# Whole fused kernel in raw Bass with hand-written semaphores: input rotation, two time-mix layers, per-category linear map, top-1 routing through a DRAM slot table, and the pipelined expert feed-forward

A Trainium2 kernel in raw Bass, reviewed for correctness before it was run.

## The reference

~~~python
import numpy as np
import jax
import jax.numpy as jnp
def _softmax(x, axis=-1):
    return jax.nn.softmax(x, axis=axis)
def _gelu(x):
    return jax.nn.gelu(x, approximate=True)
def _silu(x):
    return jax.nn.silu(x)
def _sigmoid(x):
    return jax.nn.sigmoid(x)
def _layernorm(x, axis=-1, eps=1e-05):
    m = jnp.mean(x, axis=axis, keepdims=True)
    v = jnp.var(x, axis=axis, keepdims=True)
    return (x - m) / jnp.sqrt(v + eps)
def _scatter_add(tgt, idx, src, axis=0):
    return tgt.at[idx].add(src)
def _segment_sum(src, seg, n):
    return jax.ops.segment_sum(src, seg, n)
kernel_name = 'mk_adaln_attn_ffn_d1_seqx_r8_ce030b'
def setup_inputs(seed: int=0):
    np.random.seed(seed)
    _w = jnp.asarray
    def _rec_inputs():
        import jax
        import jax.numpy as jnp
        _rk = jax.random.key(seed)
        x = -0.000125 + 0.9999 * jax.random.normal(jax.random.fold_in(_rk, 1), (8, 256, 128), jnp.float32)
        _lenS = 256 - jax.random.randint(jax.random.fold_in(_rk, 7), (8,), 0, max(1, 256 // 4) + 1, jnp.int32)
        _lenS2 = 256 - jax.random.randint(jax.random.fold_in(_rk, 8), (8,), 0, max(1, 256 // 4) + 1, jnp.int32)
        condB_deltat = jax.random.uniform(jax.random.fold_in(_rk, 11), (8,), jnp.float32, 0.0, 1.99976)
        itok_B_0_15 = jax.random.randint(jax.random.fold_in(_rk, 12), (8,), 0, 16, jnp.int32)
        return (x, condB_deltat, itok_B_0_15)
    x, condB_deltat, itok_B_0_15 = _rec_inputs()
    def _L0_cond_setup():
        import jax, jax.numpy as jnp
        import numpy as np
        B, F, T = (32, 64, 128)
        key = jax.random.key(seed)
        k1, k2, k3, k4 = jax.random.split(key, 4)
        x = jax.random.normal(k1, (B, 2 * F, T), dtype=jnp.float32)
        delta_t = jax.random.uniform(k2, (B,), dtype=jnp.float32, minval=0.5, maxval=2.0)
        amplitudes = jax.random.uniform(k3, (F,), dtype=jnp.float32, minval=0.7, maxval=1.3)
        frequencies = jax.random.uniform(k4, (F,), dtype=jnp.float32, minval=0.0, maxval=2.0 * np.pi)
        return {'x': x, 'delta_t': delta_t, 'amplitudes': amplitudes, 'frequencies': frequencies}
    _L0_cond_all = _L0_cond_setup()
    _L0_cond_in = {k: v for k, v in _L0_cond_all.items() if k in ('amplitudes', 'frequencies')}
    del _L0_cond_all
    def _L0_attn_setup():
        import jax, jax.numpy as jnp
        import numpy as np
        DECAY = 0.95
        EPS = 1e-05
        B, T, D, L = (4, 512, 128, 2)
        def _layer_norm(x, w, b):
            mu = jnp.mean(x, axis=-1, keepdims=True)
            var = jnp.mean(jnp.square(x - mu), axis=-1, keepdims=True)
            return (x - mu) * jax.lax.rsqrt(var + EPS) * w + b
        def _time_mix_layer(x, ln_w, ln_b, Wk, Wv, Wr, Wo):
            normed = _layer_norm(x, ln_w, ln_b)
            k = jnp.einsum('btd,ed->bte', normed, Wk)
            v = jnp.einsum('btd,ed->bte', normed, Wv)
            r = jax.nn.sigmoid(jnp.einsum('btd,ed->bte', normed, Wr))
            kv = k * v
            def step(state, kv_t):
                state = DECAY * state + (1.0 - DECAY) * kv_t
                return (state, state)
            init = jnp.zeros((x.shape[0], x.shape[2]), dtype=x.dtype)
            _, states = jax.lax.scan(step, init, jnp.swapaxes(kv, 0, 1))
            y = r * jnp.swapaxes(states, 0, 1)
            y = jnp.einsum('btd,ed->bte', y, Wo)
            return x + y
        key = jax.random.key(seed)
        ks = jax.random.split(key, 7)
        scale = 1.0 / np.sqrt(D)
        return {'h': jax.random.normal(ks[0], (B, T, D), dtype=jnp.float32), 'ln_w': jnp.ones((L, D), dtype=jnp.float32), 'ln_b': jnp.zeros((L, D), dtype=jnp.float32), 'Wk': jax.random.normal(ks[1], (L, D, D), dtype=jnp.float32) * scale, 'Wv': jax.random.normal(ks[2], (L, D, D), dtype=jnp.float32) * scale, 'Wr': jax.random.normal(ks[3], (L, D, D), dtype=jnp.float32) * scale, 'Wo': jax.random.normal(ks[4], (L, D, D), dtype=jnp.float32) * scale}
    _L0_attn_all = _L0_attn_setup()
    _L0_attn_in = {k: v for k, v in _L0_attn_all.items() if k in ('ln_w', 'ln_b', 'Wk', 'Wv', 'Wr', 'Wo')}
    del _L0_attn_all
    def _L0_cond2_setup():
        import jax, jax.numpy as jnp
        import numpy as np
        INPUT_DIM = 128
        OUTPUT_DIM = 128
        NUM_CATEGORIES = 16
        B, S = (32, 64)
        key = jax.random.key(seed)
        kx, kw, kb, ki = jax.random.split(key, 4)
        k = 1.0 / np.sqrt(INPUT_DIM)
        x = jax.random.normal(kx, (B, S, INPUT_DIM), dtype=jnp.float32)
        weight = jax.random.uniform(kw, (NUM_CATEGORIES, INPUT_DIM, OUTPUT_DIM), dtype=jnp.float32, minval=-k, maxval=k)
        bias = jax.random.uniform(kb, (NUM_CATEGORIES, OUTPUT_DIM), dtype=jnp.float32, minval=-k, maxval=k)
        emb_ids = jax.random.randint(ki, (B,), 0, NUM_CATEGORIES, dtype=jnp.int64)
        return {'x': x, 'emb_ids': emb_ids, 'weight': weight, 'bias': bias}
    _L0_cond2_all = _L0_cond2_setup()
    _L0_cond2_in = {k: v for k, v in _L0_cond2_all.items() if k in ('weight', 'bias')}
    del _L0_cond2_all
    def _L0_ffn_setup():
        import jax, jax.numpy as jnp
        import numpy as np
        B, S, M, E, DFF = (4, 256, 128, 8, 512)
        CAPACITY_FACTOR = 1.25
        def _top1_gate(tokens, wg, capacity):
            gates = jax.nn.softmax(tokens @ wg)
            expert_idx = jnp.argmax(gates, axis=-1)
            mask1 = jax.nn.one_hot(expert_idx, gates.shape[-1], dtype=gates.dtype)
            pos = jnp.sum(jnp.cumsum(mask1, axis=0) * mask1, axis=-1).astype(jnp.int32) - 1
            keep = (pos < capacity).astype(gates.dtype)
            mask1c = mask1 * keep[:, None]
            gates1 = jnp.sum(gates * mask1c, axis=-1)
            loc_oh = jax.nn.one_hot(pos, capacity, dtype=gates.dtype)
            combine = gates1[:, None, None] * mask1c[:, :, None] * loc_oh[:, None, :]
            dispatch = (combine > 0).astype(tokens.dtype)
            return (combine, dispatch)
        key = jax.random.key(seed)
        k = jax.random.split(key, 5)
        x = jax.random.normal(k[0], (B, S, M), dtype=jnp.float32)
        wg = jax.random.normal(k[1], (M, E), dtype=jnp.float32) * 0.02
        w1 = jax.random.normal(k[2], (E, M, DFF), dtype=jnp.float32) * 0.02
        b1 = jnp.zeros((E, DFF), dtype=jnp.float32)
        w2 = jax.random.normal(k[3], (E, DFF, M), dtype=jnp.float32) * 0.02
        b2 = jnp.zeros((E, M), dtype=jnp.float32)
        return {'x': x, 'wg': wg, 'w1': w1, 'b1': b1, 'w2': w2, 'b2': b2}
    _L0_ffn_all = _L0_ffn_setup()
    _L0_ffn_in = {k: v for k, v in _L0_ffn_all.items() if k in ('wg', 'w1', 'b1', 'w2', 'b2')}
    del _L0_ffn_all
    return {'x': x, 'condB_deltat': condB_deltat, 'itok_B_0_15': itok_B_0_15, 'L0_cond_amplitudes': _L0_cond_in['amplitudes'], 'L0_cond_frequencies': _L0_cond_in['frequencies'], 'L0_attn_ln_w': _L0_attn_in['ln_w'], 'L0_attn_ln_b': _L0_attn_in['ln_b'], 'L0_attn_Wk': _L0_attn_in['Wk'], 'L0_attn_Wv': _L0_attn_in['Wv'], 'L0_attn_Wr': _L0_attn_in['Wr'], 'L0_attn_Wo': _L0_attn_in['Wo'], 'L0_cond2_weight': _L0_cond2_in['weight'], 'L0_cond2_bias': _L0_cond2_in['bias'], 'L0_ffn_wg': _L0_ffn_in['wg'], 'L0_ffn_w1': _L0_ffn_in['w1'], 'L0_ffn_b1': _L0_ffn_in['b1'], 'L0_ffn_w2': _L0_ffn_in['w2'], 'L0_ffn_b2': _L0_ffn_in['b2']}
def reference(x, condB_deltat, itok_B_0_15, L0_cond_amplitudes, L0_cond_frequencies, L0_attn_ln_w, L0_attn_ln_b, L0_attn_Wk, L0_attn_Wv, L0_attn_Wr, L0_attn_Wo, L0_cond2_weight, L0_cond2_bias, L0_ffn_wg, L0_ffn_w1, L0_ffn_b1, L0_ffn_w2, L0_ffn_b2):
    import jax
    import jax.numpy as jnp
    def _L0_cond_ref(x, delta_t, amplitudes, frequencies):
        import jax, jax.numpy as jnp
        import numpy as np
        B, F, T = (32, 64, 128)
        Bn = x.shape[0]
        Fn = amplitudes.shape[0]
        a = amplitudes[None, :] ** delta_t[:, None]
        ang = frequencies[None, :] * delta_t[:, None]
        c = a * jnp.cos(ang)
        s = a * jnp.sin(ang)
        xr = x.reshape(Bn, Fn, 2, -1)
        x0, x1 = (xr[:, :, 0], xr[:, :, 1])
        out0 = c[..., None] * x0 - s[..., None] * x1
        out1 = s[..., None] * x0 + c[..., None] * x1
        return jnp.stack([out0, out1], axis=2).reshape(x.shape)
    def _L0_attn_ref(h, ln_w, ln_b, Wk, Wv, Wr, Wo):
        import jax, jax.numpy as jnp
        import numpy as np
        DECAY = 0.95
        EPS = 1e-05
        B, T, D, L = (4, 512, 128, 2)
        def _layer_norm(x, w, b):
            mu = jnp.mean(x, axis=-1, keepdims=True)
            var = jnp.mean(jnp.square(x - mu), axis=-1, keepdims=True)
            return (x - mu) * jax.lax.rsqrt(var + EPS) * w + b
        def _time_mix_layer(x, ln_w, ln_b, Wk, Wv, Wr, Wo):
            normed = _layer_norm(x, ln_w, ln_b)
            k = jnp.einsum('btd,ed->bte', normed, Wk)
            v = jnp.einsum('btd,ed->bte', normed, Wv)
            r = jax.nn.sigmoid(jnp.einsum('btd,ed->bte', normed, Wr))
            kv = k * v
            def step(state, kv_t):
                state = DECAY * state + (1.0 - DECAY) * kv_t
                return (state, state)
            init = jnp.zeros((x.shape[0], x.shape[2]), dtype=x.dtype)
            _, states = jax.lax.scan(step, init, jnp.swapaxes(kv, 0, 1))
            y = r * jnp.swapaxes(states, 0, 1)
            y = jnp.einsum('btd,ed->bte', y, Wo)
            return x + y
        out = h
        for i in range(Wk.shape[0]):
            out = _time_mix_layer(out, ln_w[i], ln_b[i], Wk[i], Wv[i], Wr[i], Wo[i])
        return out
    def _L0_cond2_ref(x, emb_ids, weight, bias):
        import jax, jax.numpy as jnp
        import numpy as np
        INPUT_DIM = 128
        OUTPUT_DIM = 128
        NUM_CATEGORIES = 16
        B, S = (32, 64)
        ids = emb_ids.reshape(-1).astype(jnp.int32)
        w = weight[ids]
        b = bias[ids]
        return jnp.einsum('bsi,bij->bsj', x, w) + b[:, None, :]
    def _L0_ffn_ref(x, wg, w1, b1, w2, b2):
        import jax, jax.numpy as jnp
        import numpy as np
        B, S, M, E, DFF = (4, 256, 128, 8, 512)
        CAPACITY_FACTOR = 1.25
        def _top1_gate(tokens, wg, capacity):
            gates = jax.nn.softmax(tokens @ wg)
            expert_idx = jnp.argmax(gates, axis=-1)
            mask1 = jax.nn.one_hot(expert_idx, gates.shape[-1], dtype=gates.dtype)
            pos = jnp.sum(jnp.cumsum(mask1, axis=0) * mask1, axis=-1).astype(jnp.int32) - 1
            keep = (pos < capacity).astype(gates.dtype)
            mask1c = mask1 * keep[:, None]
            gates1 = jnp.sum(gates * mask1c, axis=-1)
            loc_oh = jax.nn.one_hot(pos, capacity, dtype=gates.dtype)
            combine = gates1[:, None, None] * mask1c[:, :, None] * loc_oh[:, None, :]
            dispatch = (combine > 0).astype(tokens.dtype)
            return (combine, dispatch)
        d_model = x.shape[-1]
        tokens = x.reshape(-1, d_model)
        T = tokens.shape[0]
        num_experts = wg.shape[1]
        capacity = int(CAPACITY_FACTOR * T / num_experts)
        combine, dispatch = _top1_gate(tokens, wg, capacity)
        dispatched = jnp.einsum('sec,sm->ecm', dispatch, tokens)
        h = jax.nn.relu(jnp.einsum('ecm,emf->ecf', dispatched, w1) + b1[:, None, :])
        expert_out = jnp.einsum('ecf,efm->ecm', h, w2) + b2[:, None, :]
        combined = jnp.einsum('sec,ecm->sm', combine, expert_out)
        return combined.reshape(x.shape)
    x = x + _L0_attn_ref(_L0_cond_ref(x, condB_deltat, L0_cond_amplitudes, L0_cond_frequencies), L0_attn_ln_w, L0_attn_ln_b, L0_attn_Wk, L0_attn_Wv, L0_attn_Wr, L0_attn_Wo)
    x = x + _L0_ffn_ref(_L0_cond2_ref(x, itok_B_0_15, L0_cond2_weight, L0_cond2_bias), L0_ffn_wg, L0_ffn_w1, L0_ffn_b1, L0_ffn_w2, L0_ffn_b2)
    return x
_drawn_inputs = setup_inputs
def setup_inputs(seed=0):
    import zlib
    import numpy as np
    out = dict(_drawn_inputs(seed))
    spreads = {'L0_attn_ln_w': (1.0, 0.2),
     'L0_attn_ln_b': (0.0, 0.51),
     'L0_ffn_b1': (0.0, 0.8),
     'L0_ffn_b2': (0.0, 0.759)}
    factors = {'L0_cond2_weight': 4.462,
     'L0_cond2_bias': 8.0,
     'L0_ffn_wg': 4.47,
     'L0_ffn_w1': 8.0,
     'L0_ffn_w2': 6.937}
    for name, (base, spread) in spreads.items():
        noise = np.random.default_rng([zlib.crc32(name.encode()), seed]).standard_normal(out[name].shape)
        drawn = base * np.exp(spread * noise) if base else spread * noise
        out[name] = jnp.asarray(drawn.astype(out[name].dtype))
    for name, factor in factors.items():
        out[name] = (out[name] * factor).astype(out[name].dtype)
    return out
~~~

## The kernel

A first version; none has passed the check yet.

The kernel computes the full block on one core, with 2048 tokens in four groups of 512 and every dependency carried by an explicit semaphore. The rotation and two recurrent mixing layers run as an eight-step software pipeline over TensorE, ScalarE, VectorE and GpSimd. Each group is then mapped by its category matrices, one per batch, routed top-1 with capacity 320, and scattered as rows of activation, residual, gate and token id into a DRAM table. Expert pairs are read back, transposed, passed through both expert layers with PSUM banks in rotation, and scattered over an output that already holds the residual.

~~~python
from contextlib import ExitStack
import concourse.bass as bass
from concourse import mybir
ALU = mybir.AluOpType
ACT = mybir.ActivationFunctionType
AX_X = mybir.AxisListType.X
F32 = mybir.dt.float32
BF16 = mybir.dt.bfloat16
I32 = mybir.dt.int32
B, S, D = 8, 256, 128
J = 4
Q = 4
BT = B * S // Q
NL = 2
E, DFF = 8, 512
FC = DFF // D
NCAT = 16
NTOK = B * S
CAP = int(1.25 * NTOK / E)
SLOTS = E * CAP
PAIRS = E // 2
PC = 2 * CAP // 128
ROW = 2 * D + 2
GATE, TOK = 2 * D, 2 * D + 1
NOBODY = 1 << 20
DECAY = 0.95
EPS = 1e-5
NSTEP = Q * NL
P_LNW, P_LNB, P_B1, P_B2, P_BIAS = 0, NL, 2 * NL, 2 * NL + E * FC, 2 * NL + E * FC + E
NPAR = P_BIAS + NCAT
R_DT, R_AMP, R_FREQ = 0, Q, Q + 1
NROT = Q + 2
TWO_PI = 6.283185307179586
C1 = 6.28125
C2 = 0.0019340515136718750
C3 = TWO_PI - C1 - C2
PI_IN = 3.1415925
ROUND = 12582912.0
def build(nc, x, rot_par, itok, params, wqkv, w_cat, wg, w1, w2, out):
    ctx = ExitStack()
    with ctx:
        def sb(name, shape, dt=F32):
            return ctx.enter_context(nc.sbuf_tensor(name, shape, dt))
        def sem(name):
            return ctx.enter_context(nc.semaphore(name))
        slots = nc.dram_tensor("slots", (SLOTS + NTOK, ROW), F32).ap()
        xt = sb("xt", [128, Q, BT])
        rot = sb("rot", [128, NROT])
        par = sb("par", [128, NPAR])
        tok_id = sb("tok_id", [128, B], I32)
        wt = sb("wt", [128, NL, 4, D])
        wcat = sb("wcat", [128, B, D])
        wg_sb = sb("wg_sb", [128, E])
        w1_sb = sb("w1_sb", [128, E, DFF])
        w2_sb = sb("w2_sb", [128, E, FC, D])
        identf = sb("identf", [128, 128])
        before = sb("before", [128, 128], BF16)
        upto = sb("upto", [128, 128], BF16)
        onesb = sb("onesb", [128, 128], BF16)
        decay = sb("decay", [128, BT])
        empty = sb("empty", [128, ROW])
        mhalf = sb("mhalf", [128, J])
        rank = sb("rank", [128, J, E])
        ranki = sb("ranki", [128, J, E], I32)
        trashi = sb("trashi", [128, Q, J], I32)
        trash = sb("trash", [128, Q, J])
        cati = sb("cati", [128, B, NCAT], I32)
        catf = sb("catf", [128, B, NCAT])
        rowi = sb("rowi", [128, 1], I32)
        rowf = sb("rowf", [128, 1])
        idf = sb("idf", [128, B])
        wrow = sb("wrow", [128, B], I32)
        cat_hot = sb("cat_hot", [128, B, NCAT])
        cat_sel = sb("cat_sel", [128, B, NCAT])
        bias = sb("bias", [128, B])
        ang = sb("ang", [128, Q])
        turns = sb("turns", [128, 2, Q])
        red = sb("red", [128, 4, Q])
        sins = sb("sins", [128, 2, Q])
        cosr = sb("cosr", [128, 2, Q])
        amp = sb("amp", [128, Q])
        ac = sb("ac", [128, Q])
        asn = sb("asn", [128, Q])
        sx = sb("sx", [128, Q, BT])
        h = sb("h", [128, Q, J, D])
        xh = sb("xh", [128, Q, J, D])
        stats = sb("stats", [128, NSTEP, J, 6])
        mv = sb("mv", [128, NSTEP, J, 2])
        veps = sb("veps", [128, NSTEP, J])
        rstd = sb("rstd", [128, NSTEP, J])
        nrm = sb("nrm", [128, 2, J, D])
        xn = sb("xn", [128, 2, BT])
        vs = sb("vs", [128, 2, BT])
        th = sb("th", [128, 2, BT])
        kv = sb("kv", [128, 2, BT])
        st = sb("st", [128, 2, BT])
        y = sb("y", [128, 2, BT])
        x1t = sb("x1t", [128, 2, BT])
        yt = sb("yt", [128, 2, BT])
        rows = sb("rows", [128, Q, J, ROW])
        lmax = sb("lmax", [128, Q, J])
        ldif = sb("ldif", [128, Q, J, E])
        lexp = sb("lexp", [128, Q, J, E])
        lsum = sb("lsum", [128, Q, J])
        key = sb("key", [128, Q, J, E])
        kmax = sb("kmax", [128, Q, J])
        hot = sb("hot", [128, Q, J, E], BF16)
        cum = sb("cum", [128, Q, E])
        cumb = sb("cumb", [128, Q, E], BF16)
        hsum = sb("hsum", [128, Q, E])
        base = sb("base", [128, Q, J])
        sel = sb("sel", [128, Q, J, E])
        pos = sb("pos", [128, Q, J])
        ofs = sb("ofs", [128, Q, J])
        kept = sb("kept", [128, Q, J])
        slot = sb("slot", [128, Q, J], I32)
        got = sb("got", [128, PAIRS, PC, ROW])
        gt = sb("gt", [128, 2, 2 * CAP])
        hid = sb("hid", [128, 2, FC, CAP])
        ot = sb("ot", [128, 2, 2 * CAP])
        fin = sb("fin", [128, PAIRS, PC, D])
        bank = [ctx.enter_context(nc.psum_tensor(f"bank{i}", [128, 512], F32)) for i in range(8)]
        psT, psK, psV, psR, psO, psX, psY, psS = bank
        logits = psS[:, 0:J * E].rearrange("p (j e) -> p j e", j=J)
        before_ps = psS[:, 64:64 + J * E].rearrange("p (j e) -> p j e", j=J)
        x_in = [sem(f"x_in{q}") for q in range(Q)]
        rot_in, tok_in, par_in, wg_in = sem("rot_in"), sem("tok_in"), sem("par_in"), sem("wg_in")
        wt_in = [sem(f"wt_in{l}") for l in range(NL)]
        wcat_in = [sem(f"wcat_in{b}") for b in range(B)]
        w1_in = [sem(f"w1_in{i}") for i in range(PAIRS)]
        w2_in = [sem(f"w2_in{i}") for i in range(PAIRS)]
        slots_empty = sem("slots_empty")
        zeroed, ident_ok, tri_ok, consts_ok, iotas_ok = (sem("zeroed"), sem("ident_ok"), sem("tri_ok"),
                                                         sem("consts_ok"), sem("iotas_ok"))
        empty_ok, tables_ok, wrow_ok, bias_ok, cat_step = (sem("empty_ok"), sem("tables_ok"), sem("wrow_ok"),
                                                           sem("bias_ok"), sem("cat_step"))
        ang_step, angles_ok, sin_ok, cos_step, amp_ok, rot_ok = (sem("ang_step"), sem("angles_ok"), sem("sin_ok"),
                                                                 sem("cos_step"), sem("amp_ok"), sem("rot_ok"))
        sx_ok, h_ok = sem("sx_ok"), sem("h_ok")
        stat_step, mv_ok, veps_ok, rstd_ok, nrm_ok, tp_ok, xn_ok = (
            sem("stat_step"), sem("mv_ok"), sem("veps_ok"), sem("rstd_ok"), sem("nrm_ok"), sem("tp_ok"), sem("xn_ok"))
        v_mm, r_mm, k_mm, vs_ok, th_ok, kv_ok, st_ok, y_ok, wo_ok, res_ok, xh_ok = (
            sem("v_mm"), sem("r_mm"), sem("k_mm"), sem("vs_ok"), sem("th_ok"), sem("kv_ok"), sem("st_ok"),
            sem("y_ok"), sem("wo_ok"), sem("res_ok"), sem("xh_ok"))
        x1_tp, x1t_ok, lin_ok, yt_ok, yrow_tp, yrow_ok, logit_ok = (
            sem("x1_tp"), sem("x1t_ok"), sem("lin_ok"), sem("yt_ok"), sem("yrow_tp"), sem("yrow_ok"), sem("logit_ok"))
        lmax_ok, ldif_ok, lexp_ok, lsum_ok, gate_ok, key_ok, kmax_ok, hot_ok = (
            sem("lmax_ok"), sem("ldif_ok"), sem("lexp_ok"), sem("lsum_ok"), sem("gate_ok"), sem("key_ok"),
            sem("kmax_ok"), sem("hot_ok"))
        base_ok, hsum_ok, cum_ok, cumb_ok, before_ok, sel_ok, pos_ok, ofs_ok, kept_ok, slot_ok = (
            sem("base_ok"), sem("hsum_ok"), sem("cum_ok"), sem("cumb_ok"), sem("before_ok"), sem("sel_ok"),
            sem("pos_ok"), sem("ofs_ok"), sem("kept_ok"), sem("slot_ok"))
        scattered, out_first = sem("scattered"), sem("out_first")
        in_got = [sem(f"in_got{i}") for i in range(PAIRS)]
        rest_got = [sem(f"rest_got{i}") for i in range(PAIRS)]
        g_tp, gt_a, gt_v, hid_mm, hid_a, hid_v, out_mm, ot_ok, o_tp, fin_ok, out_done = (
            sem("g_tp"), sem("gt_a"), sem("gt_v"), sem("hid_mm"), sem("hid_a"), sem("hid_v"), sem("out_mm"),
            sem("ot_ok"), sem("o_tp"), sem("fin_ok"), sem("out_done"))
        x_q = x.rearrange("(q p) w -> q p w", q=Q)
        out_q = out.rearrange("(q p j) d -> q p j d", q=Q, j=J)
        slots_p = slots[0:SLOTS, :].rearrange("(i c p) w -> i p c w", c=PC, p=128)
        def hid_parts(e):
            return [FC * e + fc for fc in range(FC)]
        block = ctx.enter_context(nc.Block())
        @block.sync
        def _(sp):
            sp.dma_start(rot[:, :], rot_par).then_inc(rot_in, 16)
            sp.dma_start(xt[:, 0, :], x_q[0]).then_inc(x_in[0], 16)
            sp.dma_start(wt[:, 0, :, :], wqkv[:, 0, :, :]).then_inc(wt_in[0], 16)
            sp.dma_start(xt[:, 1, :], x_q[1]).then_inc(x_in[1], 16)
            sp.dma_start(xt[:, 2, :], x_q[2]).then_inc(x_in[2], 16)
            sp.dma_start(xt[:, 3, :], x_q[3]).then_inc(x_in[3], 16)
            sp.dma_start(wt[:, 1, :, :], wqkv[:, 1, :, :]).then_inc(wt_in[1], 16)
            sp.wait_ge(empty_ok, 2)
            for i in range(PAIRS):
                sp.dma_start(slots_p[i], empty[:, :].unsqueeze(1).to_broadcast([128, PC, ROW])
                             ).then_inc(slots_empty, 16)
            for i in range(PAIRS):
                sp.dma_start(w1_sb[:, 2 * i:2 * i + 2, :], w1[:, 2 * i:2 * i + 2, :]).then_inc(w1_in[i], 16)
                sp.dma_start(w2_sb[:, 2 * i:2 * i + 2, :, :], w2[:, 2 * i:2 * i + 2, :, :]).then_inc(w2_in[i], 16)
            for q in range(Q):
                sp.wait_ge(res_ok, Q + q + 1)
                sp.dma_start(out_q[q], rows[:, q, :, D:2 * D]).then_inc(out_first, 16)
            sp.wait_ge(scattered, 16 * Q * J)
            for i in range(PAIRS):
                sp.dma_start(got[:, i, :, 0:D], slots_p[i][:, :, 0:D]).then_inc(in_got[i], 16)
                sp.dma_start(got[:, i, :, D:ROW], slots_p[i][:, :, D:ROW]).then_inc(rest_got[i], 16)
        @block.gpsimd
        def _(pool):
            pool.iota(rowi[:, :], pattern=[[0, 1]], base=0, channel_multiplier=1).then_inc(iotas_ok, 1)
            pool.memset(mhalf[:, :], -0.5).then_inc(consts_ok, 1)
            pool.wait_ge(rot_in, 16)
            pool.tensor_tensor(amp[:, :], rot[:, R_AMP:R_AMP + 1].to_broadcast([128, Q]), rot[:, R_DT:R_DT + Q],
                               ALU.pow).then_inc(amp_ok, 1)
            pool.iota(cati[:, :, :], pattern=[[0, B], [1, NCAT]], base=0, channel_multiplier=0).then_inc(iotas_ok, 1)
            pool.iota(ranki[:, :, :], pattern=[[0, J], [-1, E]], base=E, channel_multiplier=0).then_inc(iotas_ok, 1)
            pool.iota(trashi[:, :, :], pattern=[[BT, Q], [1, J]], base=SLOTS, channel_multiplier=J
                      ).then_inc(iotas_ok, 1)
            pool.memset(identf[:, :], 0.0).then_inc(zeroed, 1)
            pool.wait_ge(zeroed, 1)
            pool.affine_select(out=identf[:, :], in_=identf[:, :], compare_op=ALU.not_equal, fill=1.0, base=0,
                               pattern=[[-1, 128]], channel_multiplier=1).then_inc(ident_ok, 1)
            pool.wait_ge(empty_ok, 1)
            pool.iota(empty[:, TOK:TOK + 1].bitcast(I32), pattern=[[0, 1]], base=NOBODY, channel_multiplier=0
                      ).then_inc(empty_ok, 1)
            def power(n):
                pool.wait_ge(mv_ok, J * (n + 1))
                pool.tensor_scalar(veps[:, n, :], mv[:, n, :, 1], EPS, None, ALU.add).then_inc(veps_ok, 1)
                pool.wait_ge(veps_ok, n + 1)
                if n == 0:
                    pool.wait_ge(consts_ok, 1)
                pool.tensor_tensor(rstd[:, n, :], veps[:, n, :], mhalf[:, :], ALU.pow).then_inc(rstd_ok, 1)
            def gather_maps(b):
                pool.indirect_dma_start(wcat[:, b, :], None, w_cat,
                                        bass.IndirectOffsetOnAxis(ap=wrow[:, b:b + 1], axis=0)
                                        ).then_inc(wcat_in[b], 16)
            def add_x(q):
                pool.wait_ge(res_ok, q + 1)
                pool.tensor_tensor(xh[:, q, :, :], h[:, q, :, :],
                                   xt[:, q, :].rearrange("p (j d) -> p j d", j=J), ALU.add).then_inc(xh_ok, 1)
            power(0)
            for q in range(Q):
                pool.iota(rows[:, q, :, TOK].bitcast(I32), pattern=[[1, J]], base=BT * q, channel_multiplier=J
                          ).then_inc(iotas_ok, 1)
            power(1)
            for t in (before, upto):
                pool.memset(t[:, :], 1.0).then_inc(zeroed, 1)
            pool.memset(onesb[:, :], 1.0).then_inc(consts_ok, 1)
            pool.wait_ge(zeroed, 3)
            pool.affine_select(out=before[:, :], in_=before[:, :], compare_op=ALU.is_gt, fill=0.0, base=0,
                               pattern=[[1, 128]], channel_multiplier=-1).then_inc(tri_ok, 1)
            pool.affine_select(out=upto[:, :], in_=upto[:, :], compare_op=ALU.is_ge, fill=0.0, base=0,
                               pattern=[[1, 128]], channel_multiplier=-1).then_inc(tri_ok, 1)
            power(2)
            pool.wait_ge(wrow_ok, 1)
            for b in range(B):
                gather_maps(b)
                if b == 3:
                    power(3)
            for n in range(Q, NSTEP):
                add_x(n - Q)
                power(n)
            def scatter(q):
                pool.wait_ge(slot_ok, q + 1)
                pool.wait_ge(gate_ok, q + 1)
                pool.wait_ge(yrow_ok, q + 1)
                if q == 0:
                    pool.wait_ge(slots_empty, 16 * PAIRS)
                    pool.wait_ge(iotas_ok, 4 + Q)
                for j in range(J):
                    pool.indirect_dma_start(slots, bass.IndirectOffsetOnAxis(ap=slot[:, q, j:j + 1], axis=0),
                                            rows[:, q, j, :], None).then_inc(scattered, 16)
            for q in range(Q):
                scatter(q)
            pool.wait_ge(out_first, 16 * Q)
            for i in range(PAIRS):
                for c in range(PC):
                    pool.wait_ge(fin_ok, PC * i + c + 1)
                    pool.indirect_dma_start(
                        out, bass.IndirectOffsetOnAxis(ap=got[:, i, c, TOK:TOK + 1].bitcast(I32), axis=0),
                        fin[:, i, c, :], None, bounds_check=NTOK - 1, oob_is_err=False).then_inc(out_done, 16)
            pool.wait_ge(out_done, 16 * PAIRS * PC)
        @block.scalar
        def _(act):
            act.dma_start(tok_id[:, :], itok.to_broadcast([128, B])).then_inc(tok_in, 16)
            act.dma_start(par[:, :], params).then_inc(par_in, 16)
            act.dma_start(wg_sb[:, :], wg).then_inc(wg_in, 16)
            act.wait_ge(angles_ok, 1)
            act.activation(sins[:, :, :], red[:, 2:4, :], ACT.Sin).then_inc(sin_ok, 1)
            act.wait_ge(rot_ok, 1)
            for q in range(Q):
                act.wait_ge(x_in[q], 16)
                act.activation(sx[:, q, :], xt[:, q, :], ACT.Copy, scale=asn[:, q:q + 1]).then_inc(sx_ok, 1)
            def evac_xn(n):
                l = n // Q
                act.wait_ge(tp_ok, n + 1)
                if n == 0:
                    act.wait_ge(par_in, 16)
                if n >= 2:
                    act.wait_ge(r_mm, n - 1)
                act.activation(xn[:, n % 2, :].rearrange("d (p j) -> d j p", j=J),
                               psT[:, :].rearrange("d (j p) -> d j p", j=J), ACT.Identity,
                               bias=par[:, P_LNB + l:P_LNB + l + 1], scale=par[:, P_LNW + l:P_LNW + l + 1]
                               ).then_inc(xn_ok, 1)
            def evac_vr(n):
                act.wait_ge(v_mm, n + 1)
                if n >= 2:
                    act.wait_ge(kv_ok, n - 1)
                act.activation(vs[:, n % 2, :], psV[:, :], ACT.Copy, scale=0.5 * (1.0 - DECAY)).then_inc(vs_ok, 1)
                act.wait_ge(r_mm, n + 1)
                if n >= 2:
                    act.wait_ge(y_ok, n - 1)
                act.activation(th[:, n % 2, :], psR[:, :], ACT.Tanh, scale=0.5).then_inc(th_ok, 1)
            def post_x1t(q):
                act.wait_ge(x1_tp, q + 1)
                if q >= 2:
                    act.wait_ge(lin_ok, q - 1)
                act.activation(x1t[:, q % 2, :], psX[:, :], ACT.Copy).then_inc(x1t_ok, 1)
            def post_yt(q):
                act.wait_ge(lin_ok, q + 1)
                if q == 0:
                    act.wait_ge(bias_ok, 1)
                if q >= 2:
                    act.wait_ge(yrow_tp, q - 1)
                for b2 in range(2):
                    part = [t.rearrange("d (j b f) -> d b j f", j=J, b=2)[:, b2] for t in (yt[:, q % 2, :], psY[:, :])]
                    last = act.activation(part[0], part[1], ACT.Identity, bias=bias[:, 2 * q + b2:2 * q + b2 + 1])
                last.then_inc(yt_ok, 1)
            def post_rows(q):
                act.wait_ge(yrow_tp, q + 1)
                act.activation(rows[:, q, :, 0:D], psX[:, :].rearrange("p (j d) -> p j d", j=J), ACT.Copy
                               ).then_inc(yrow_ok, 1)
            def post_exp(q):
                act.wait_ge(ldif_ok, q + 1)
                act.activation(lexp[:, q, :, :], ldif[:, q, :, :], ACT.Exp).then_inc(lexp_ok, 1)
            for slot_n in range(NSTEP + 3 + 1):
                n = slot_n
                if 1 <= n <= NSTEP:
                    evac_vr(n - 1)
                if n < NSTEP:
                    evac_xn(n)
                q = n - (Q + 2)
                if 0 <= q < Q:
                    post_x1t(q)
                    post_yt(q)
                    post_exp(q)
                    post_rows(q)
            def gather_t(i):
                act.wait_ge(g_tp, i + 1)
                if i >= 2:
                    act.wait_ge(hid_mm, 2 * FC * (i - 1))
                act.activation(gt[:, i % 2, 0:512], bank[0][:, :], ACT.Copy).then_inc(gt_a, 1)
            def relu(e):
                for n in hid_parts(e)[0::2]:
                    act.wait_ge(hid_mm, n + 1)
                    if e >= 2:
                        act.wait_ge(out_mm, e - 1)
                    act.activation(hid[:, e % 2, n % FC, :], bank[2 + n % 3][:, 0:CAP], ACT.Relu,
                                   bias=par[:, P_B1 + n:P_B1 + n + 1]).then_inc(hid_a, 1)
            def out_t(e):
                act.wait_ge(out_mm, e + 1)
                if e >= 4:
                    act.wait_ge(o_tp, e // 2 - 1)
                act.activation(ot[:, (e // 2) % 2, (e % 2) * CAP:(e % 2 + 1) * CAP], bank[5][:, 0:CAP], ACT.Identity,
                               bias=par[:, P_B2 + e:P_B2 + e + 1]).then_inc(ot_ok, 1)
            gather_t(0)
            for e in range(E):
                relu(e)
                if e % 2 == 0 and e // 2 + 1 < PAIRS:
                    gather_t(e // 2 + 1)
                if e >= 1:
                    out_t(e - 1)
            out_t(E - 1)
        @block.tensor
        def _(pe):
            def transposes(n):
                pe.wait_ge(nrm_ok, n + 1)
                if n == 0:
                    pe.wait_ge(ident_ok, 1)
                else:
                    pe.wait_ge(xn_ok, n)
                for j in range(J):
                    last = pe.transpose(psT[:, j * 128:(j + 1) * 128], nrm[:, n % 2, j, :], identf[:, :])
                last.then_inc(tp_ok, 1)
            def project(n):
                l = n // Q
                if n % Q == 0:
                    pe.wait_ge(wt_in[l], 16)
                pe.wait_ge(xn_ok, n + 1)
                if n >= 1:
                    pe.wait_ge(vs_ok, n)
                pe.matmul(psV[:, :], wt[:, l, 1, :], xn[:, n % 2, :], start=True, stop=True).then_inc(v_mm, 1)
                if n >= 1:
                    pe.wait_ge(kv_ok, n)
                pe.matmul(psK[:, :], wt[:, l, 0, :], xn[:, n % 2, :], start=True, stop=True).then_inc(k_mm, 1)
                if n >= 1:
                    pe.wait_ge(th_ok, n)
                pe.matmul(psR[:, :], wt[:, l, 2, :], xn[:, n % 2, :], start=True, stop=True).then_inc(r_mm, 1)
            def mix_out(n):
                l = n // Q
                pe.wait_ge(y_ok, n + 1)
                if n >= 1:
                    pe.wait_ge(res_ok, n)
                yj = y[:, n % 2, :].rearrange("d (p j) -> d j p", j=J)
                for j in range(J):
                    last = pe.matmul(psO[:, j * 128:(j + 1) * 128], yj[:, j, :], wt[:, l, 3, :], start=True, stop=True)
                last.then_inc(wo_ok, 1)
            def post_x1(q):
                pe.wait_ge(res_ok, Q + q + 1)
                if q >= 1:
                    pe.wait_ge(yrow_ok, q)
                for j in range(J):
                    last = pe.transpose(psX[:, j * 128:(j + 1) * 128], rows[:, q, j, D:2 * D], identf[:, :])
                last.then_inc(x1_tp, 1)
            def post_linear(q):
                pe.wait_ge(x1t_ok, q + 1)
                if q >= 1:
                    pe.wait_ge(yt_ok, q)
                for b2 in range(2):
                    pe.wait_ge(wcat_in[2 * q + b2], 16)
                    part = [t.rearrange("d (j b f) -> d b j f", j=J, b=2)[:, b2] for t in (psY[:, :], x1t[:, q % 2, :])]
                    last = pe.matmul(part[0], wcat[:, 2 * q + b2, :], part[1], start=True, stop=True)
                last.then_inc(lin_ok, 1)
            def post_gate(q):
                pe.wait_ge(yt_ok, q + 1)
                if q == 0:
                    pe.wait_ge(wg_in, 16)
                else:
                    pe.wait_ge(ldif_ok, q)
                for j in range(J):
                    last = pe.matmul(logits[:, j, :], yt[:, q % 2, j * 128:(j + 1) * 128], wg_sb[:, :],
                                     start=True, stop=True)
                last.then_inc(logit_ok, 1)
                for j in range(J):
                    last = pe.transpose(psX[:, j * 128:(j + 1) * 128], yt[:, q % 2, j * 128:(j + 1) * 128],
                                        identf[:, :])
                last.then_inc(yrow_tp, 1)
            def post_before(q):
                pe.wait_ge(hot_ok, q + 1)
                if q == 0:
                    pe.wait_ge(tri_ok, 2)
                    pe.wait_ge(consts_ok, 2)
                else:
                    pe.wait_ge(cumb_ok, q)
                    pe.wait_ge(sel_ok, q)
                for j in range(J):
                    terms = [(upto if i < j else before, hot[:, q, i, :]) for i in range(J)]
                    if q:
                        terms.append((onesb, cumb[:, q - 1, :]))
                    for i, (lhsT, rhs) in enumerate(terms):
                        last = pe.matmul(before_ps[:, j, :], lhsT[:, :], rhs, start=(i == 0),
                                         stop=(i == len(terms) - 1))
                last.then_inc(before_ok, 1)
            for n in range(NSTEP + 3 + 1):
                if 0 <= n - 2 < NSTEP:
                    mix_out(n - 2)
                if n < NSTEP:
                    transposes(n)
                    project(n)
                q = n - (Q + 2)
                if 0 <= q < Q:
                    post_x1(q)
                    post_linear(q)
                    post_gate(q)
                    post_before(q)
            def gather_t(i):
                pe.wait_ge(in_got[i], 16)
                if i >= 1:
                    pe.wait_ge(gt_a, i)
                    pe.wait_ge(gt_v, i)
                for c in range(PC):
                    last = pe.transpose(bank[c // 4][:, (c % 4) * 128:(c % 4 + 1) * 128], got[:, i, c, 0:D],
                                        identf[:, :])
                last.then_inc(g_tp, 1)
            def hidden(e):
                i = e // 2
                if e % 2 == 0:
                    pe.wait_ge(w1_in[i], 16)
                    pe.wait_ge(gt_a, i + 1)
                    pe.wait_ge(gt_v, i + 1)
                for n in hid_parts(e):
                    if n >= 3:
                        pe.wait_ge(hid_v if (n - 3) % 2 else hid_a, (n - 3) // 2 + 1)
                    pe.matmul(bank[2 + n % 3][:, 0:CAP], w1_sb[:, e, (n % FC) * 128:(n % FC + 1) * 128],
                              gt[:, i % 2, (e % 2) * CAP:(e % 2 + 1) * CAP], start=True, stop=True
                              ).then_inc(hid_mm, 1)
            def outer(e):
                if e % 2 == 0:
                    pe.wait_ge(w2_in[e // 2], 16)
                if e >= 1:
                    pe.wait_ge(ot_ok, e)
                for n in hid_parts(e):
                    pe.wait_ge(hid_v if n % 2 else hid_a, n // 2 + 1)
                    last = pe.matmul(bank[5][:, 0:CAP], w2_sb[:, e, n % FC, :], hid[:, e % 2, n % FC, :],
                                     start=(n % FC == 0), stop=(n % FC == FC - 1))
                last.then_inc(out_mm, 1)
            def back(i):
                pe.wait_ge(ot_ok, 2 * i + 2)
                if i >= 1:
                    pe.wait_ge(fin_ok, PC * i)
                for c in range(PC):
                    last = pe.transpose(bank[6 + c // 4][:, (c % 4) * 128:(c % 4 + 1) * 128],
                                        ot[:, i % 2, c * 128:(c + 1) * 128], identf[:, :])
                last.then_inc(o_tp, 1)
            gather_t(0)
            hidden(0)
            for e in range(E):
                if e + 1 < E:
                    if e % 2:
                        gather_t((e + 1) // 2)
                    hidden(e + 1)
                outer(e)
                if e % 2 == 0 and e:
                    back(e // 2 - 1)
            back(PAIRS - 1)
        @block.vector
        def _(dve):
            steps = {}
            def link(ins, s):
                steps[s.name] = steps.get(s.name, 0) + 1
                ins.then_inc(s, 1)
                dve.wait_ge(s, steps[s.name])
            dve.wait_ge(rot_in, 16)
            link(dve.tensor_scalar(ang[:, :], rot[:, R_DT:R_DT + Q], rot[:, R_FREQ:R_FREQ + 1], None, ALU.mult),
                 ang_step)
            link(dve.tensor_scalar(turns[:, 0, :], ang[:, :], 1.0 / TWO_PI, ROUND, ALU.mult, ALU.add), ang_step)
            link(dve.tensor_scalar(turns[:, 1, :], turns[:, 0, :], -ROUND, None, ALU.add), ang_step)
            link(dve.scalar_tensor_tensor(red[:, 0, :], turns[:, 1, :], -C1, ang[:, :], ALU.mult, ALU.add), ang_step)
            link(dve.scalar_tensor_tensor(red[:, 1, :], turns[:, 1, :], -C2, red[:, 0, :], ALU.mult, ALU.add),
                 ang_step)
            link(dve.scalar_tensor_tensor(red[:, 0, :], turns[:, 1, :], -C3, red[:, 1, :], ALU.mult, ALU.add),
                 ang_step)
            dve.tensor_scalar(red[:, 2, :], red[:, 0, :], 0.5, None, ALU.mult)
            dve.tensor_scalar(red[:, 3, :], red[:, 0, :], PI_IN, -PI_IN, ALU.min, ALU.max).then_inc(angles_ok, 1)
            dve.memset(empty[:, :], 0.0).then_inc(empty_ok, 1)
            dve.wait_ge(sin_ok, 1)
            link(dve.tensor_tensor(cosr[:, 0, :], sins[:, 0, :], sins[:, 0, :], ALU.mult), cos_step)
            link(dve.tensor_scalar(cosr[:, 1, :], cosr[:, 0, :], -2.0, 1.0, ALU.mult, ALU.add), cos_step)
            dve.wait_ge(amp_ok, 1)
            dve.tensor_tensor(asn[:, :], amp[:, :], sins[:, 1, :], ALU.mult).then_inc(rot_ok, 1)
            link(dve.tensor_tensor(ac[:, :], amp[:, :], cosr[:, 1, :], ALU.mult), cos_step)
            def rotate(q):
                half = BT // 2
                hq = h[:, q, :, :].rearrange("p j d -> p (j d)")
                dve.wait_ge(sx_ok, q + 1)
                dve.scalar_tensor_tensor(hq[:, 0:half], xt[:, q, 0:half], ac[:, q:q + 1], sx[:, q, half:BT],
                                         ALU.mult, ALU.subtract)
                dve.scalar_tensor_tensor(hq[:, half:BT], xt[:, q, half:BT], ac[:, q:q + 1], sx[:, q, 0:half],
                                         ALU.mult, ALU.add).then_inc(h_ok, 1)
            def norm_stats(n):
                q = n % Q
                if n < Q:
                    dve.wait_ge(h_ok, q + 1)
                else:
                    dve.wait_ge(res_ok, q + 1)
                for j in range(J):
                    dve.bn_stats(stats[:, n, j, :], h[:, q, j, :]).then_inc(stat_step, 1)
                for j in range(J):
                    dve.wait_ge(stat_step, J * n + j + 1)
                    dve.bn_aggr(mv[:, n, j, :], stats[:, n, j, :]).then_inc(mv_ok, 1)
            def normalize(n):
                dve.wait_ge(rstd_ok, n + 1)
                if n >= 2:
                    dve.wait_ge(tp_ok, n - 1)
                for j in range(J):
                    last = dve.tensor_scalar(nrm[:, n % 2, j, :], h[:, n % Q, j, :], mv[:, n, j, 0:1],
                                             rstd[:, n, j:j + 1], ALU.subtract, ALU.mult)
                last.then_inc(nrm_ok, 1)
            def times(n):
                dve.wait_ge(k_mm, n + 1)
                dve.wait_ge(vs_ok, n + 1)
                dve.tensor_tensor(kv[:, n % 2, :], psK[:, :], vs[:, n % 2, :], ALU.mult).then_inc(kv_ok, 1)
            def scan(n):
                dve.wait_ge(kv_ok, n + 1)
                if n == 0:
                    dve.wait_ge(tables_ok, 2)
                dve.tensor_tensor_scan(st[:, n % 2, :], decay[:, :], kv[:, n % 2, :], 0.0, ALU.mult, ALU.add
                                       ).then_inc(st_ok, 1)
            def gate_y(n):
                dve.wait_ge(st_ok, n + 1)
                dve.wait_ge(th_ok, n + 1)
                if n >= 2:
                    dve.wait_ge(wo_ok, n - 1)
                dve.scalar_tensor_tensor(y[:, n % 2, :], th[:, n % 2, :], 1.0, st[:, n % 2, :], ALU.add, ALU.mult
                                         ).then_inc(y_ok, 1)
            def residual(n):
                q = n % Q
                dve.wait_ge(wo_ok, n + 1)
                ps = psO[:, :].rearrange("p (j d) -> p j d", j=J)
                if n < Q:
                    dve.tensor_tensor(h[:, q, :, :], ps, h[:, q, :, :], ALU.add).then_inc(res_ok, 1)
                else:
                    dve.wait_ge(xh_ok, q + 1)
                    dve.tensor_tensor(rows[:, q, :, D:2 * D], ps, xh[:, q, :, :], ALU.add).then_inc(res_ok, 1)
            def tables():
                dve.memset(decay[:, :], DECAY).then_inc(tables_ok, 1)
                dve.wait_ge(tables_ok, 1)
                dve.memset(decay[:, :].rearrange("p (b t) -> p b t", b=2)[:, :, 0:1], 0.0).then_inc(tables_ok, 1)
            def category():
                dve.wait_ge(iotas_ok, 4)
                dve.wait_ge(tok_in, 16)
                dve.tensor_copy(rowf[:, :], rowi[:, :])
                dve.tensor_copy(catf[:, :, :], cati[:, :, :])
                dve.tensor_copy(rank[:, :, :], ranki[:, :, :])
                dve.tensor_copy(trash[:, :, :], trashi[:, :, :])
                link(dve.tensor_copy(idf[:, :], tok_id[:, :]), cat_step)
                dve.tensor_scalar(wrow[:, :], idf[:, :], float(D), rowf[:, 0:1], ALU.mult, ALU.add
                                  ).then_inc(wrow_ok, 1)
                link(dve.tensor_tensor(cat_hot[:, :, :], catf[:, :, :],
                                       idf[:, :].unsqueeze(2).to_broadcast([128, B, NCAT]), ALU.is_equal), cat_step)
                dve.wait_ge(par_in, 16)
                link(dve.tensor_tensor(cat_sel[:, :, :], cat_hot[:, :, :],
                                       par[:, P_BIAS:P_BIAS + NCAT].unsqueeze(1).to_broadcast([128, B, NCAT]),
                                       ALU.mult), cat_step)
                dve.tensor_reduce(bias[:, :], cat_sel[:, :, :], AX_X, ALU.add).then_inc(bias_ok, 1)
            def gate(q):
                dve.wait_ge(logit_ok, q + 1)
                link(dve.tensor_reduce(lmax[:, q, :], logits, AX_X, ALU.max), lmax_ok)
                dve.tensor_tensor(ldif[:, q, :, :], logits, lmax[:, q, :].unsqueeze(2).to_broadcast([128, J, E]),
                                  ALU.subtract).then_inc(ldif_ok, 1)
                dve.wait_ge(ldif_ok, q + 1)
                link(dve.scalar_tensor_tensor(key[:, q, :, :], ldif[:, q, :, :], 0.0, rank[:, :, :],
                                              ALU.is_ge, ALU.mult), key_ok)
                link(dve.tensor_reduce(kmax[:, q, :], key[:, q, :, :], AX_X, ALU.max), kmax_ok)
                dve.tensor_tensor(hot[:, q, :, :], key[:, q, :, :],
                                  kmax[:, q, :].unsqueeze(2).to_broadcast([128, J, E]), ALU.is_equal
                                  ).then_inc(hot_ok, 1)
                dve.scalar_tensor_tensor(base[:, q, :], kmax[:, q, :], -float(CAP), trash[:, q, :],
                                         ALU.mult, ALU.subtract).then_inc(base_ok, 1)
                dve.wait_ge(hot_ok, q + 1)
                if q + 1 < Q:
                    link(dve.tensor_reduce(hsum[:, q, :], hot[:, q, :, :].rearrange("p j e -> p e j"), AX_X, ALU.add),
                         hsum_ok)
                    if q:
                        dve.tensor_tensor(cum[:, q, :], cum[:, q - 1, :], hsum[:, q, :], ALU.add).then_inc(cum_ok, 1)
                    else:
                        dve.tensor_copy(cum[:, q, :], hsum[:, q, :]).then_inc(cum_ok, 1)
                    dve.wait_ge(cum_ok, q + 1)
                    dve.tensor_copy(cumb[:, q, :], cum[:, q, :]).then_inc(cumb_ok, 1)
                dve.wait_ge(lexp_ok, q + 1)
                link(dve.tensor_reduce(lsum[:, q, :], lexp[:, q, :, :], AX_X, ALU.add), lsum_ok)
                dve.reciprocal(rows[:, q, :, GATE], lsum[:, q, :]).then_inc(gate_ok, 1)
            def place(q):
                dve.wait_ge(before_ok, q + 1)
                link(dve.tensor_tensor(sel[:, q, :, :], before_ps, hot[:, q, :, :], ALU.mult), sel_ok)
                link(dve.tensor_reduce(pos[:, q, :], sel[:, q, :, :], AX_X, ALU.add), pos_ok)
                dve.wait_ge(base_ok, q + 1)
                link(dve.scalar_tensor_tensor(ofs[:, q, :], pos[:, q, :], float(SLOTS), base[:, q, :],
                                              ALU.add, ALU.add), ofs_ok)
                link(dve.scalar_tensor_tensor(kept[:, q, :], pos[:, q, :], float(CAP), ofs[:, q, :],
                                              ALU.is_lt, ALU.mult), kept_ok)
                dve.tensor_tensor(slot[:, q, :], kept[:, q, :], trash[:, q, :], ALU.add).then_inc(slot_ok, 1)
            for n in range(NSTEP + 3 + 1):
                if n < Q:
                    rotate(n)
                if n < NSTEP:
                    norm_stats(n)
                if n == 0:
                    tables()
                if 0 <= n - 1 < NSTEP:
                    times(n - 1)
                if n < NSTEP:
                    normalize(n)
                if n == 0:
                    category()
                if 0 <= n - 1 < NSTEP:
                    scan(n - 1)
                if 0 <= n - 2 < NSTEP:
                    residual(n - 2)
                if 0 <= n - 1 < NSTEP:
                    gate_y(n - 1)
                q = n - (Q + 2)
                if 0 <= q < Q:
                    gate(q)
                    place(q)
            def gather_t(i):
                dve.wait_ge(g_tp, i + 1)
                if i >= 2:
                    dve.wait_ge(hid_mm, 2 * FC * (i - 1))
                dve.tensor_copy(gt[:, i % 2, 512:2 * CAP], bank[1][:, 0:2 * CAP - 512]).then_inc(gt_v, 1)
            def relu(e):
                for n in hid_parts(e)[1::2]:
                    dve.wait_ge(hid_mm, n + 1)
                    if e >= 2:
                        dve.wait_ge(out_mm, e - 1)
                    dve.tensor_scalar(hid[:, e % 2, n % FC, :], bank[2 + n % 3][:, 0:CAP],
                                      par[:, P_B1 + n:P_B1 + n + 1], 0.0, ALU.add, ALU.max).then_inc(hid_v, 1)
            def finish(i):
                dve.wait_ge(o_tp, i + 1)
                dve.wait_ge(rest_got[i], 16)
                for c in range(PC):
                    dve.scalar_tensor_tensor(fin[:, i, c, :], bank[6 + c // 4][:, (c % 4) * 128:(c % 4 + 1) * 128],
                                             got[:, i, c, GATE:GATE + 1], got[:, i, c, D:2 * D], ALU.mult, ALU.add
                                             ).then_inc(fin_ok, 1)
            gather_t(0)
            for e in range(E):
                relu(e)
                if e % 2 == 0 and e // 2 + 1 < PAIRS:
                    gather_t(e // 2 + 1)
                if e % 2 and e > 1:
                    finish(e // 2 - 1)
            finish(PAIRS - 1)
def kernel(**inputs):
    import numpy as np
    import concourse.bacc as bacc
    from concourse.bass_utils import run_bass_kernel_spmd
    a = {k: np.asarray(v) for k, v in inputs.items()}
    def cols(v):
        return v.reshape(-1, D).T
    laid = {
        "x": a["x"].reshape(Q * 128, BT),
        "rot_par": np.concatenate([
            np.repeat(a["condB_deltat"].reshape(Q, 2).T, S // J, axis=0),
            np.tile(a["L0_cond_amplitudes"], 2)[:, None],
            np.tile(a["L0_cond_frequencies"], 2)[:, None]], axis=1),
        "itok": a["itok_B_0_15"].reshape(1, B),
        "params": np.concatenate([cols(a["L0_attn_ln_w"]), cols(a["L0_attn_ln_b"]), cols(a["L0_ffn_b1"]),
                                  cols(a["L0_ffn_b2"]), cols(a["L0_cond2_bias"])], axis=1),
        "wqkv": np.stack([a["L0_attn_Wk"], a["L0_attn_Wv"], a["L0_attn_Wr"], a["L0_attn_Wo"]],
                         axis=1).transpose(3, 0, 1, 2),
        "w_cat": a["L0_cond2_weight"].reshape(NCAT * D, D),
        "wg": a["L0_ffn_wg"],
        "w1": a["L0_ffn_w1"].transpose(1, 0, 2),
        "w2": a["L0_ffn_w2"].reshape(E, FC, D, D).transpose(2, 0, 1, 3),
    }
    nc = bacc.Bacc("TRN2", target_bir_lowering=False, num_devices=1)
    arrays, args = {}, []
    for name, v in laid.items():
        v = np.ascontiguousarray(v)
        arrays[name] = v
        args.append(nc.dram_tensor(name, v.shape, mybir.dt.from_np(v.dtype), kind="ExternalInput").ap())
    out = nc.dram_tensor("out", (NTOK, D), F32, kind="ExternalOutput").ap()
    build(nc, *args, out)
    r = run_bass_kernel_spmd(nc, [arrays], core_ids=[0])
    return r.results[0]["out"].reshape(B, S, D)
~~~

## The check

The check is the build for the chip, then a run in the instruction-level simulator with its race detector on. The run must end, and the outputs must be finite and agree with the reference within bounds. The ways it can end:

A. it passes
B. a data race: two accesses to the same memory (SBUF, PSUM or DRAM) that nothing orders, a PSUM bank conflict among them
C. a semaphore race: a wait that different increments can meet, or an increment or clear that is not ordered with a wait and can change what the wait sees
D. deadlock or hang: instructions wait on each other for ever, whether the build finds the cycle, the simulator stops, or the run times out
E. NaN or inf turns up in an output or on the way
F. wrong values: finite, but they differ from the reference by more than the check allows
G. a read of memory that was never written or still holds another tile's data, or an access out of bounds
H. the build refuses the kernel: no space, an operand or instruction that the hardware rules do not allow, or a check of the builder such as low-precision accumulation
I. the chip stops the program with an error

## The review, before the run

**Layouts and numerics: safe.**
- Row `p` of group `q` holds tokens `512q+4p+j`. Its halves are x0 and x1 of one frequency, matching the reference reshape.
- `decay` is zeroed at columns 0 and 256, so state resets per batch. `vs` carries 0.5·0.05, and `(th+1)*st` gives sigmoid times state.
- The `upto`/`before`/`onesb` sums count earlier tokens exclusively. `slot` becomes `320e+pos`, or a private trash row, so scatter indices are unique.
- SBUF use is about 186 KiB per partition, there are about 109 semaphores, and all eight banks are allocated.

**Attention-phase buffers: safe.**
- psT is released by `xn_ok`, psV by `vs_ok`, psK by `kv_ok`, psR by `th_ok`, psO by `res_ok`.
- psX alternates under `x1t_ok` and `yrow_ok`; psY is released by `yt_ok`.
- `nrm`, `xn`, `vs`, `th` and `y` are double buffered, each with an n-2 release wait.
- psS holds both `logits` and `before_ps`. `post_gate(q)` waits only on `yt_ok` and `ldif_ok`, so a collision with VectorE's `sel` read of q-1 looks possible. The Trainium skill's PSUM page makes same-bank overlap an error even at different columns. However, `post_x1(q)` waits `res_ok, Q + q + 1`, and VectorE issues that residual after `place(q-1)`. The order holds.

**Semaphores shared by several producers: safe.** `empty_ok` goes VectorE, then GpSimd, in order. `slots_empty`, `scattered` and `out_first` are waited on only at their totals.

**Attention pipeline order: safe.** In slot 6, `post_x1(0)` needs `residual(4)`, which needs `mix_out(4)`, already issued. `gate(0)` needs the logits and exp, and neither waits on later VectorE work. All scatters complete.

**Expert pipeline: least trusted.** Hidden parts rotate over three banks, `bank[2 + n % 3]`, but each expert has four parts. Part n waits for part n-3: `pe.wait_ge(hid_v if (n - 3) % 2 else hid_a, (n - 3) // 2 + 1)`. ScalarE drains even parts and VectorE odd parts.

TensorE issues `gather_t(0)`, `hidden(0)`, `hidden(1)`, `outer(0)`, `gather_t(1)`. Inside `hidden(1)`:
- n=4 needs `hid_v>=1` (part 1): met by `relu(0)`.
- n=5 needs `hid_a>=2` (part 2): met by `relu(0)`.
- n=6 needs `hid_v>=2` (part 3): met by `relu(0)`.
- n=7 needs `hid_a>=3` (part 4): belongs to `relu(1)`. Parts 4 and 7 share bank 3, so this wait is genuine.

ScalarE issues `gather_t(0)`, `relu(0)`, `gather_t(1)`, `relu(1)`. At e=0 the condition `e % 2 == 0 and e // 2 + 1 < PAIRS` is true, so `gather_t(1)` precedes `relu(1)`. It begins with `act.wait_ge(g_tp, i + 1)`, that is `g_tp>=2`.

Only TensorE's `gather_t(1)` raises `g_tp` to 2, and it stands after `hidden(1)` and `outer(0)`. TensorE holds at part 7 with `hid_a` at 2, and ScalarE holds with `g_tp` at 1. VectorE is also parked in its own `gather_t(1)`. GpSimd then waits for `fin_ok` for ever. No data or timing can avoid this cycle.

A cure is to run both consumers' `gather_t(e//2+1)` after `relu(e+1)`, or to move TensorE's gather ahead of `hidden(1)`.

**What could fail earlier.** Builder objections are possible, for instance to GpSimd `pow` in `tensor_tensor` or `ACT.Copy` with a pointer scale. A detector that treats each indirect scatter as touching all of `slots` would report the unordered scatters. Neither is shown by the code.

Chances: A 1%, B 5%, C 2%, D 84%, E 1%, F 1%, G 1%, H 4%, I 1%.

Forecast: D

## The result

The version deadlocked.

~~~text
DeadlockException: Deadlock detected!
simulate(): machine quiescent with 16 timeline(s) still parked — deadlock:
  core 0 I-1482: parked on SemWait { wait: SyncWait { sync_type: semaphore, id: 198, ant_name: Some("g_tp"), wait_mode: sem_ge_imm, wait_value: Some(2), wait_reg: None }, receive_overhead_ns: 7 }
  core 0 I-1484: parked on DeviceAcquire { device: Engine { engine: DVE, component: WAIT_STAGE }, role: OTHER, parts: DeviceParts { mask: 65535, mode: 0 } }
  core 0 I-1486: parked on DeviceAcquire { device: Engine { engine: DVE, component: WAIT_STAGE }, role: OTHER, parts: DeviceParts { mask: 65535, mode: 0 } }
  core 0 I-1488: parked on DeviceAcquire { device: Engine { engine: DVE, component: WAIT_STAGE }, role: OTHER, parts: DeviceParts { mask: 65535, mode: 0 } }
  core 0 I-1569: parked on SemWait { wait: SyncWait { sync_type: semaphore, id: 97, ant_name: Some("barrier_Pool_Activation_PE_DVE_SP_release"), wait_mode: sem_ge_imm, wait_value: Some(1), wait_reg: None }, receive_overhead_ns: 0 }
  core 0 I-246: parked on SemWait { wait: SyncWait { sync_type: semaphore, id: 207, ant_name: Some("fin_ok"), wait_mode: sem_ge_imm, wait_value: Some(1), wait_reg: None }, receive_overhead_ns: 8 }
  core 0 I-456: parked on SemWait { wait: SyncWait { sync_type: semaphore, id: 198, ant_name: Some("g_tp"), wait_mode: sem_ge_imm, wait_value: Some(2), wait_reg: None }, receive_overhead_ns: 8 }
  core 0 I-458: parked on DeviceAcquire { device: Engine { engine: Activation, component: WAIT_STAGE }, role: OTHER, parts: DeviceParts { mask: 65535, mode: 0 } }
  core 0 I-460: parked on DeviceAcquire { device: Engine { engine: Activation, component: WAIT_STAGE }, role: OTHER, parts: DeviceParts { mask: 65535, mode: 0 } }
  core 0 I-462: parked on DeviceAcquire { device: Engine { engine: Activation, component: WAIT_STAGE }, role: OTHER, parts: DeviceParts { mask: 65535, mode: 0 } }
  core 0 I-464: parked on DeviceAcquire { device: Engine { engine: Activation, component: WAIT_STAGE }, role: OTHER, parts: DeviceParts { mask: 65535, mode: 0 } }
  core 0 I-870: parked on DeviceAcquire { device: Engine { engine: PE, component: WAIT_STAGE }, role: OTHER, parts: DeviceParts { mask: 65535, mode: 0 } }
  core 0 I-870: parked on SemWait { wait: SyncWait { sync_type: semaphore, id: 202, ant_name: Some("hid_a"), wait_mode: sem_ge_imm, wait_value: Some(3), wait_reg: None }, receive_overhead_ns: 29 }
  core 0 I-872: parked on DeviceAcquire { device: Engine { engine: PE, component: WAIT_STAGE }, role: OTHER, parts: DeviceParts { mask: 65535, mode: 0 } }
  Core 0: PE waits for ACT, ACT waits for PE.
[cut]
~~~

## The repair

A later version passed the same check. Against the failing version:

~~~diff
--- before.py
+++ after.py
@@ -346,10 +346,10 @@
             gather_t(0)
             for e in range(E):
                 relu(e)
-                if e % 2 == 0 and e // 2 + 1 < PAIRS:
-                    gather_t(e // 2 + 1)
                 if e >= 1:
                     out_t(e - 1)
+                if e % 2 and e + 1 < E:
+                    gather_t((e + 1) // 2)
             out_t(E - 1)
         @block.tensor
         def _(pe):
@@ -675,8 +675,8 @@
             gather_t(0)
             for e in range(E):
                 relu(e)
-                if e % 2 == 0 and e // 2 + 1 < PAIRS:
-                    gather_t(e // 2 + 1)
+                if e % 2 and e + 1 < E:
+                    gather_t((e + 1) // 2)
                 if e % 2 and e > 1:
                     finish(e // 2 - 1)
             finish(PAIRS - 1)
~~~

## Which parts matter

Each of these was run through the same check:

- only the part of the repair at lines 349 to 353 (from `if e % 2 == 0 and e // 2 + 1 < PAIRS:`) of the failing version: passed the check
- only the part of the repair at lines 678 to 679 (from `if e % 2 == 0 and e // 2 + 1 < PAIRS:`) of the failing version: deadlocked, as before

## Why

The fault is a cycle between TensorE and ScalarE in the expert loop, caused by where ScalarE's call to `gather_t` stands.

**TensorE's order.** It issues `gather_t(0)`, `hidden(0)`, then at e=0 `hidden(1)` and `outer(0)`, and only at e=1 `gather_t(1)`. The transposes in `gather_t` are the only source of `g_tp`, one increment per pair.

**ScalarE's order.** It issues `gather_t(0)`, `relu(0)`, `gather_t(1)`, `relu(1)`. The second gather comes early because `if e % 2 == 0 and e // 2 + 1 < PAIRS:` is true at e=0.

**The count.** Hidden parts share three banks through `bank[2 + n % 3]`, and each expert has four parts. The wait before part n is `pe.wait_ge(hid_v if (n - 3) % 2 else hid_a, (n - 3) // 2 + 1)`.
- Expert 1 has parts 4 to 7. Parts 4, 5 and 6 wait for parts 1, 2 and 3 to be drained, which `relu(0)` does on the two engines.
- Part 7 waits for part 4, which is `hid_a` at 3. `relu(0)` on ScalarE drains parts 0 and 2, so `hid_a` stops at 2. The third increment belongs to `relu(1)`.

ScalarE does not reach `relu(1)`. It stands in `gather_t(1)` at `act.wait_ge(g_tp, i + 1)`, which asks for 2. TensorE's `gather_t(1)` lies behind part 7. Each engine's needed increment is behind the other's wait.

**The message.** It shows waits on `hid_a` at 3 and on `g_tp` at 2, and its last line before the cut says `PE waits for ACT, ACT waits for PE.` TensorE also asks for `hid_a` at 3 in `outer(1)`, but that call comes after its `gather_t(1)`, so with `g_tp` short of 2 the blocked wait is part 7. A second `g_tp` wait has entries for the DVE wait stage after it: VectorE has the same early gather. The `fin_ok` wait at 1 is GpSimd's first output scatter, starved downstream.

**The repair.** The ScalarE change decides. Run alone it passed; the VectorE change alone deadlocked as before. With it, ScalarE runs `relu(1)`, raises `hid_a` to 3, and part 7 goes. `outer(0)` then needs only parts 0 to 3 and the `w2_in[0]` load. TensorE reaches `gather_t(1)` and raises `g_tp` to 2, and ScalarE's gather follows. This removes the cycle itself and does not merely silence the check. No wait was deleted.

**Why VectorE's early gather is harmless.** In the expert phase, before its own `gather_t(1)`, TensorE needs from VectorE only `gt_v` at 1 and `hid_v` at 2. `gather_t(0)` and `relu(0)` give both, and on VectorE they stand before `gather_t(1)`. The early gather stays harmless for later pairs: the last part of an odd expert is n=8m+7, which waits for 8m+4, an even part that ScalarE drains, and the `fin_ok` that `back(1)` asks for comes from `finish(0)`, which VectorE issues before its `gather_t(3)`. VectorE simply waits there. Its edit may shorten that wait, but no timing is shown.

**The move behind `out_t`.** The repair also puts ScalarE's gather after `out_t(e - 1)`. Read from the code, placing it directly after the odd `relu(e)` and before `out_t(e - 1)` would also close no cycle (not run). Moving TensorE's gather ahead of the odd `hidden` call is another order that reads as free of this cycle (not run).

## On a chip

It would hang on a chip too: the two waits depend on each other by program order alone, and the Trainium skill's page on debugging hangs names an unsatisfiable set of semaphore waits as a cause. The TensorE page says only weight loads are pulled ahead while matmuls keep program order, so the chip's reordering would not free the cycle. No chip run is shown.

## The review in hindsight

The review was right. The deciding step was working out the wait of every part of `hidden(1)` with numbers, ending in "n=7 needs `hid_a>=3` (part 4): belongs to `relu(1)`", and then placing TensorE's `gather_t(1)` after `hidden(1)` and `outer(0)`. Both wait values in the tool's message are the ones it named. It also kept VectorE out of the cycle, calling it only "also parked".

The first cure reads as sound but moves more than is needed: "run both consumers' `gather_t(e//2+1)` after `relu(e+1)`". Moving ScalarE's alone passed. The code shows why: the part-7 wait is on an even part, so it selects `hid_a`, and TensorE needs nothing from VectorE's `relu(1)` before its own gather.

Its closing doubts about GpSimd `pow`, `ACT.Copy` with a pointer scale and the scatters into `slots` did not materialise: the repair leaves those lines alone and passes.

## What to carry to other kernels

When several engines share a hand-ordered pipeline, write out each engine's program order around every prefetch step, and check that no engine waits for a producer's later step before doing the work that lets the producer get there. Take special care when the number of rotating buffers is smaller than the parts per trip, as with three banks for four parts here: the last part then needs a drain from the same trip. Work out which engine that drain falls on, since an early prefetch on that engine closes a cycle if the producer's own prefetch step stands behind that part, while the same order on another engine may only wait.
